# A change to a kernel

A Trainium2 kernel in raw Bass. Each change is traced through the code before it is run; then its result is given, and at the end why.

## The inputs

From the reference program:

~~~python
kernel_name = 'mk_vit_tower_d1_tok_img768_r4_a4e7ed'
~~~

The reference program's inputs, by name, type and shape:

~~~text
x: float32 [16, 3, 64, 64]
L0_tok_W0: float32 [64, 48]
L0_tok_b0: float32 [64]
L0_tok_W1: float32 [64, 192]
L0_tok_b1: float32 [64]
L0_tok_W2: float32 [64, 768]
L0_tok_b2: float32 [64]
L0_tok_Wf: float32 [192, 192]
L0_tok_bf: float32 [192]
L0_tok_idx0: int32 [4096]
L0_tok_idx1: int32 [1024]
L0_tok_idx2: int32 [256]
L0_attn_w_qkv: float32 [192, 576]
L0_attn_w_out: float32 [192, 192]
L0_attn_b_out: float32 [192]
L0_attn_ln_g: float32 [192]
L0_attn_ln_b: float32 [192]
L0_ffn_Wr: float32 [16, 192]
L0_ffn_W1: float32 [16, 192, 768]
L0_ffn_b1: float32 [16, 768]
L0_ffn_W2: float32 [16, 768, 192]
L0_ffn_b2: float32 [16, 192]
~~~

## The kernel

This version passes the check below. Parts that the changes do not touch are left out, as marked.

~~~python
import concourse.bass as bass
from concourse import mybir
from contextlib import ExitStack
def vit_tower(nc, x0, x1, x2, w0t, w1t, w2t, b012, wft, bf, idx0, idx1, idx2, w_qkv, w_out, b_out, ln_g, ln_b,
              wrt, ew1, eb1, ew2, eb2, c_ident, c_tri, c_interp1, c_interp2, c_iota, out):
    fp32, bf16, i32 = mybir.dt.float32, mybir.dt.bfloat16, mybir.dt.int32
    ALU, ACT, AX = mybir.AluOpType, mybir.ActivationFunctionType, mybir.AxisListType
    ds = bass.ds
    P = 128
    B, T, E = out.shape
    TT = T // P
    NT = B * TT
    GP = 16
    C0, C1, C2 = (a.shape[1] // B for a in (x0, x1, x2))
    T1, T2 = idx1.shape[0] // GP, idx2.shape[0] // GP
    EM = w0t.shape[1]
    KH = E // 2
    HD, HEADS = 16, E // 16
    U, HU = 4, HEADS // 4
    HH = HEADS // 2
    NPART = 3
# ... lines 22 to 28 stand in the diff
    PAIRS = TOPK * NT
    NTILE = PAIRS + NE - 1
    CG = 8
    EPS = 1e-5
    SCALE = 1.0 / HD ** 0.5
# ... lines 34 to 39 stand in the diff
    ctx = ExitStack()
    with ctx:
        def sb(name, shape, dt=fp32):
            return ctx.enter_context(nc.sbuf_tensor(name, shape, dt))
        def ps(name, shape):
# ... lines 45 to 48 left out
        ident16 = sb("ident16", [P, P], bf16)
        tri = sb("tri", [P, P])
        tri16 = sb("tri16", [P, P], bf16)
        ones16 = sb("ones16", [P, P], bf16)
# ... lines 53 to 68 stand in the diff
        bout_b = sb("bout_b", [P, E])
        lng_b = sb("lng_b", [P, E])
        lnb_b = sb("lnb_b", [P, E])
        i0 = sb("i0", [P, TT, GP], i32)
        i1 = sb("i1", [P, T1 * GP // P], i32)
        i2 = sb("i2", [P, T2 * GP // P], i32)
        n_shared, n_pixels = 17800, 5840
        shared = sb("shared", [P, n_shared])
        pixels = sb("pixels", [P, n_pixels])
        def carve(memory, size):
            at = [0]
            def part(shape, dt=fp32):
                n = 1
                for d in shape[1:]:
                    n *= d
                if dt == bf16:
                    n //= 2
                a = memory[0:shape[0], at[0]:at[0] + n]
                at[0] += n
                assert at[0] <= size
                if dt != fp32:
                    a = a.bitcast(dt)
                names = "abcd"[:len(shape) - 1]
                if len(shape) == 2:
                    return a
                return a.rearrange(f"p ({' '.join(names)}) -> p {' '.join(names)}",
                                   **dict(zip(names[1:], shape[2:])))
            return part
        early_pixels = carve(pixels, n_pixels)
        g2 = early_pixels([P, T2 * GP // P, B * C2])
# ... lines 99 to 110 stand in the diff
        rs1 = sb("rs1", [P, TT])
        var1 = sb("var1", [P, TT])
        xn1 = sb("xn1", [P, TT, E])
        x1T = sb("x1T", [KH, 2, T])
        early = carve(shared, n_shared)
        qk = early([KH, 2, NPART, 2, T], bf16)
        qkr = [early([KH, 2 * T]) for which in range(2)]
        qs = [early([KM, HEADS, T], bf16) for p in range(2)]
        ks = [early([KM, HEADS, T], bf16) for p in range(2)]
        v = [sb(f"v{p}", [P, TT, HEADS, 2 * HD]) for p in range(2)]
        negmax = sb("negmax", [P, TT, HEADS])
        nmr = sb("nmr", [P, 2, TT, HH])
# ... lines 123 to 128 stand in the diff
        onT = sb("onT", [KH, 2 * T])
        yb = sb("yb", [P, TT, E])
        st2 = sb("st2", [P, TT, 6])
        mv2 = sb("mv2", [P, TT, 2])
        rs2 = sb("rs2", [P, TT])
        var2 = sb("var2", [P, TT])
        yn = sb("yn", [P, TT, E])
        yg = sb("yg", [P, TT, E])
        yl = sb("yl", [P, TT, E])
# ... lines 138 to 141 left out
        xrow = sb("xrow", [P, NT, E])
        x2T = sb("x2T", [KH, 2 * T])
        lg = sb("lg", [P, NT, NE])
        x2c = sb("x2c", [P, TT, E])
        padrow = sb("padrow", [P, E])
        tokid_i = sb("tokid_i", [P, NT], i32)
        padid_i = sb("padid_i", [P, NTILE], i32)
        late = carve(shared, n_shared)
        onehot = carve(pixels, n_pixels)
# ... lines 151 to 185 left out
        w2b = [late([P, FC, E]) for p in range(2)]
        b2b = [late([P, E]) for p in range(2)]
        NB = 4
        xt = [late([P, E]) for b in range(NB)]
# ... lines 190 to 195 left out
        ysum = [late([P, E]) for b in range(NB)]
        CT, NC = 4, NT // 4
        pair1 = carve(shared, n_shared)([P, NT, E])
        BK = ps("BK", [P, 8, 512])
        S, ST, M0, M1 = BK[:, 0:HU, :], BK[:, HU:2 * HU, :], BK[:, 6, :], BK[:, 7, :]
# ... lines 201 to 219 stand in the diff
            step(-1, 1, True, True, False, False, False)
            step(0, 0, True, True, True, False, False)
            step(1, 1, True, True, True, True, False)
            step(2, 0, True, True, True, True, True)
            with eng.Fori(1, B // 2 - 2) as k:
                step(2 * k + 1, 1, True, True, True, True, True)
                step(2 * k + 2, 0, True, True, True, True, True)
            step(B - 3, (B - 3) % 2, True, True, True, True, True)
            step(B - 2, (B - 2) % 2, False, True, True, True, True)
            step(B - 1, (B - 1) % 2, False, False, True, True, True)
            step(B, B % 2, False, False, False, True, True)
            step(B + 1, (B + 1) % 2, False, False, False, False, True)
        def apart(eng):
            eng.wait_ge(s["ld_const"], n_const)
        def more(n):
            return not isinstance(n, int) or n + 1 < B
        def half(i, p):
            return (i - p) // 2
        def wait_prev(eng, which, count):
            if not (isinstance(count, int) and count <= 0):
                eng.wait_ge(which, count)
        def tile_at(k, n):
            return k + n // 4, n % 4
        def moe_loads(sp):
            sp.wait_ge(s["r_tab"], 1)
            def expert(t):
                return sp.value_load(tab[0:1, ds(t, 1)], min_val=0, max_val=NE - 1)
            def fresh(t):
                if isinstance(t, int) and t < 2:
                    return None
                return sp.value_load(r_new[0:1, ds(t, 1)], min_val=0, max_val=1)
            def first(t, p):
                e, new = expert(t), fresh(t)
                wait_prev(sp, s["m_s1"], t - 1)
                sp.dma_start(w1b[p][0:KH, :, :], ew1[ds(e, 1), :, :].rearrange("a (c p) f -> p (a c) f", p=KH),
                             cond=new) \
                    .then_inc(s[f"m_wa{p}"], 16)
                sp.dma_start(w1b[p][KH:KH + 1, 1, :], eb1[ds(e, 1), :], cond=new).then_inc(s[f"m_wa{p}"], 16)
            def second(t, p):
                e, new = expert(t), fresh(t)
                wait_prev(sp, s["m_s2"], t - 1)
                sp.dma_start(w2b[p][:, :, :], ew2[ds(e, 1), :, :].rearrange("a (c p) d -> p (a c) d", p=P),
# ... lines 262 to 264 left out
                sp.dma_start(b2b[p][:, :], eb2[ds(e, 1), :].rearrange("a d -> (a d)").partition_broadcast(P),
# ... lines 266 to 278 left out
            for c in range(NC):
                at = slice(c * CT, (c + 1) * CT)
# ... lines 281 to 288 left out
        def moe_tensor(pe):
            pe.wait_ge(s["r_cnt"], 1)
            f = r_cnt[:, :, :].rearrange("p t e -> p (t e)")
            nc.tensor.matmul(M0, tri16[:, :], f, start=True, stop=True).then_inc(s["pe_rank"], 1)
            nc.tensor.matmul(M1, ones16[:, :], f, start=True, stop=True).then_inc(s["pe_tot"], 1)
# ... lines 294 to 356 left out
        def moe_vector(dve):
# ... lines 358 to 367 left out
            dve.wait_ge(s["dve_lg"], B)
# ... lines 369 to 384 left out
            V.tensor_tensor(r_cnt[:, :, :], r_hot[0][:, :, :], r_hot[1][:, :, :], ALU.add).then_inc(s["r_cnt"], 1)
# ... lines 386 to 420 left out
            for c in range(PAIRS // CG):
                b, at = c % 2, slice(c * CG, (c + 1) * CG)
# ... lines 423 to 453 left out
            def biased(q, r):
# ... lines 455 to 458 left out
                V.tensor_tensor(ysum[r][:, :], Y[p], b2b[p][:, :], ALU.add).then_inc(s["m_y"], 1)
# ... lines 460 to 470 left out
            for c in range(NC):
                dve.wait_ge(s[f"ld_p{c}"], 32)
                for k, rows in ((0, xrow), (1, pair1)):
                    for t in range(c * CT, (c + 1) * CT):
                        last = V.scalar_tensor_tensor(hr[:, t, :], rows[:, t, :], r_gate[k][:, t:t + 1], hr[:, t, :],
                                                      ALU.mult, ALU.add)
# ... lines 477 to 479 left out
        def moe_gpsimd(pool):
            tok = r_id[:, :, :].rearrange("p k t -> p (k t)")
            for c in range(PAIRS // CG):
# ... lines 483 to 485 left out
                nc.gpsimd.tensor_tensor(oh_v[c % 2][:, :, :], oh_hi[c % 2][:, :, :],
                                        tok[:, c * CG:(c + 1) * CG].unsqueeze(2).to_broadcast([P, CG, NTILE]),
                                        ALU.mult).then_inc(s["oh_id"], 1)
            pool.wait_ge(s["r_meta"], 2)
            pool.wait_ge(s["ld_pad"], 16)
            pool.wait_ge(s["st_x2"], 16)
            def rows(t):
# ... lines 493 to 501 left out
            for t in range(NB):
                rows(t)
            for t in range(NTILE):
                if t + NB < NTILE:
                    rows(t + NB)
                place(t)
        @block.sync
        def _(sp):
            sp.dma_start(i0[:, :, :], idx0.rearrange("(c p g) -> p c g", c=TT, g=GP)).then_inc(s["ld_idx0"], 16)
            sp.dma_start(i2[:, :], idx2.rearrange("(p c) -> p c", p=P)).then_inc(s["ld_idx2"], 16)
# ... lines 512 to 521 stand in the diff
                (bout_b[:, :], b_out.partition_broadcast(P)), (lng_b[:, :], ln_g.partition_broadcast(P)),
                (lnb_b[:, :], ln_b.partition_broadcast(P)),
# ... lines 524 to 532 stand in the diff
                sp.wait_ge(s["act_nmT"], 2 * i + v + 1)
                sp.dma_start(qs[p][KS:KM, v * HH:(v + 1) * HH, :], nmT[:, v, :]).then_inc(s[f"ld_mx{v}"], 16)
            def st_qk(n, p, which):
                apart(sp)
                sp.wait_ge(s["pool_k3" if which else "pool_q3"], n + 1)
                sp.dma_start(qk_d[p, which].rearrange("b (c r) t -> r b c t", r=KH), qk[:, which, :, :, :]) \
                    .then_inc(s[f"st_qk{p}"], 16)
            def ld_qk(p, m, which):
                sp.wait_ge(s[f"st_qk{p}"], 32 * m + 16 * which + 16)
                src = qk_d[p, which]
                if which:
                    for at, part in enumerate(KPART):
                        sp.dma_start(ks[p][at * HD:(at + 1) * HD, :, :],
                                     src[part].rearrange("(d h) t -> d h t", d=HD)).then_inc(s[f"ld_qk{p}"], 16)
                    return
                at = 0
                for nq in range(NPART, 0, -1):
# ... lines 550 to 559 stand in the diff
                    a_mx(i, p, 0)
                if tb:
                    m = half(n, q)
                    st_qk(n, q, 0)
                    ld_qk(q, m, 0)
                    st_qk(n, q, 1)
                if att:
# ... lines 567 to 576 stand in the diff
            sp.dma_start(g1_d.rearrange("(p c) n -> p c n", p=P), g1r[:, :, :]).then_inc(s["st_g1"], 16)
# ... lines 578 to 584 stand in the diff
            moe_loads(sp)
# ... lines 586 to 627 stand in the diff
                for c in range(2):
                    for t in range(TT):
                        last = transpose(M0[0:KH, (c * TT + t) * P:(c * TT + t + 1) * P],
                                         xn1[:, t, c * KH:(c + 1) * KH], P)
                last.then_inc(s["pe_x1T"], 1)
            def f_qk(n, which, free, done):
                pe.wait_ge(free, n + 1)
                for h in range(2):
                    at = which * E + h * KH
                    for c in range(2):
                        last = nc.tensor.matmul(M0[0:KH, h * T:(h + 1) * T], wqkv[:, c, at:at + KH], x1T[:, c, :],
                                                start=(c == 0), stop=(c == 1))
                last.then_inc(done, 1)
            def f_v(n):
                pe.wait_ge(s["dve_k"], n + 1)
                for t in range(TT):
                    for c in range(2):
                        last = nc.tensor.matmul(M0[:, t * E:(t + 1) * E], x1T[:, c, t * P:(t + 1) * P],
                                                wqkv[:, c, 2 * E:3 * E], start=(c == 0), stop=(c == 1))
                last.then_inc(s["pe_v"], 1)
            def a_s(i, p, u):
                if u == 0:
                    pe.wait_ge(s[f"ld_qk{p}"], N_QK * half(i, p) + N_QK)
                wait_prev(pe, s["dve_max"], U * i + u)
                for t in range(TT):
                    for a in range(HU):
                        h = HU * u + a
                        last = nc.tensor.matmul(S[:, a, t * T:(t + 1) * T], qs[p][0:KS, h, t * P:(t + 1) * P],
                                                ks[p][0:KS, h, :], start=True, stop=True)
                last.then_inc(s["pe_s"], 1)
            def a_nmT(i, v):
# ... lines 659 to 663 left out
                last.then_inc(s["pe_nmT"], 1)
            def a_st(i, p, u):
                if u % 2 == 0:
                    pe.wait_ge(s[f"ld_mx{u // 2}"], 16 * (i + 1))
                wait_prev(pe, s["act_exp"], U * i + u)
                for t in range(TT):
                    for a in range(HU):
                        h = HU * u + a
                        last = nc.tensor.matmul(ST[:, a, t * T:(t + 1) * T], ks[p][:, h, t * P:(t + 1) * P],
                                                qs[p][:, h, :], start=True, stop=True)
                last.then_inc(s["pe_st"], 1)
            def a_pv(i, p, u):
                if u == 0:
                    pe.wait_ge(s["act_v"], i + 1)
                pe.wait_ge(s["act_exp"], U * i + u + 1)
                for t in range(TT):
                    for a in range(HU):
                        last = nc.tensor.matmul(M1[32 * a:32 * a + 32, 0:T], v[p][:, t, HU * u + a, :],
                                                pT[u % 2][:, a, t * T:(t + 1) * T],
                                                start=(t == 0), stop=(t == TT - 1))
                last.then_inc(s["pe_pv"], 1)
            def b_oT(j, t):
                if t == 0:
                    pe.wait_ge(s["act_oT"], U * j + U)
# ... lines 688 to 691 left out
                last.then_inc(s["pe_oT"], 1)
            def b_onT(j):
# ... lines 694 to 699 left out
                last.then_inc(s["pe_onT"], 1)
            def b_y(j):
                pe.wait_ge(s["act_onT"], j + 1)
                for t in range(TT):
                    for c in range(2):
                        last = nc.tensor.matmul(M1[:, t * E:(t + 1) * E],
                                                onT[:, (c * TT + t) * P:(c * TT + t + 1) * P], wo[:, c, :],
                                                start=(c == 0), stop=(c == 1))
                last.then_inc(s["pe_yat"], 1)
            def b_x2T(j):
# ... lines 710 to 714 left out
                last.then_inc(s["pe_x2T"], 1)
            def b_lg(j):
# ... lines 717 to 722 left out
                last.then_inc(s["pe_lg"], 1)
            def step(i, p, ta, tb, att, clo, fin):
                n2, n, j, j2 = i + 2, i + 1, i - 1, i - 2
                if att:
                    a_s(i, p, 0)
                if clo:
                    pe.wait_ge(s["act_oT"], U * j + 3)
# ... lines 730 to 734 left out
                if att:
# ... lines 736 to 738 left out
                if tb:
                    f_qk(n, 0, s["act_x1T"], s["pe_q"])
                if att:
# ... lines 742 to 745 left out
                if tb:
                    f_qk(n, 1, s["dve_q"], s["pe_k"])
                if att:
                    a_s(i, p, 3)
                if clo:
                    if att:
                        pe.wait_ge(s["act_nmT"], 2 * i + 1)
                    b_onT(j)
                if att:
                    a_st(i, p, 0)
# ... lines 756 to 762 stand in the diff
                if att:
                    pe.wait_ge(s["dve_yb"], j + 1) if clo else pe.wait_ge(s["act_nmT"], 2 * i + 1)
                    a_nmT(i, 1)
                    a_st(i, p, 1)
                if ta:
# ... lines 768 to 784 stand in the diff
                    elif clo:
                        pe.wait_ge(s["dve_yb"], j + 1)
                    b_x2T(j2)
                if att:
                    a_st(i, p, 2)
                if ta:
                    f_h(n2)
                if fin:
                    b_lg(j2)
                if att:
# ... lines 795 to 821 stand in the diff
                nc.scalar.activation(x1T[:, :, :].rearrange("p c t -> p (c t)"), M0[0:KH, :], ACT.Copy) \
                    .then_inc(s["act_x1T"], 1)
            def f_qk(n, p, which, scale, ready, done):
                act.wait_ge(ready, n + 1)
                if which == 0:
                    wait_prev(act, s[f"st_qk{1 - p}"], 32 * half(n + 1, 1 - p))
                nc.scalar.activation(qk[:, which, 0, :, :].rearrange("p h t -> p (h t)"), M0[0:KH, :], ACT.Copy,
                                     scale=scale).then_inc(done, 1)
            def f_qk2(n, which, ready, done):
                act.wait_ge(ready, n + 1)
                nc.scalar.activation(qk[:, which, 1, :, :].rearrange("p h t -> p (h t)"), qkr[which][:, :], ACT.Copy) \
                    .then_inc(done, 1)
            def f_v(n, p):
                act.wait_ge(s["pe_v"], n + 1)
                wait_prev(act, s["pe_pv"], U * (n - 1))
                nc.scalar.activation(v[p][:, :, :, 0:HD],
                                     M0[:, 0:TT * E].rearrange("p (t h d) -> p t h d", t=TT, d=HD), ACT.Copy) \
                    .then_inc(s["act_v"], 1)
            def a_nmT(i, v):
                act.wait_ge(s["pe_nmT"], 2 * i + v + 1)
                nc.scalar.activation(nmT[:, v, :], M1[0:NPART * HH, 0:T], ACT.Copy).then_inc(s["act_nmT"], 1)
            def a_exp(i, u):
                act.wait_ge(s["pe_st"], U * i + u + 1)
                wait_prev(act, s["pe_pv"], U * i + u - 1)
                nc.scalar.activation(pT[u % 2][:, :, :], ST[:, :, :], ACT.Exp).then_inc(s["act_exp"], 1)
            def a_oT(i, u):
                act.wait_ge(s["pe_pv"], U * i + u + 1)
                if u == 0:
                    wait_prev(act, s["pe_oT"], TT * i)
                nc.scalar.activation(oT[:, u, :], M1[0:HU * 32, 0:T], ACT.Copy).then_inc(s["act_oT"], 1)
            def b_onT(j):
                act.wait_ge(s["pe_onT"], j + 1)
                wait_prev(act, s["pe_yat"], j)
                nc.scalar.activation(onT[:, :], M1[0:KH, :], ACT.Copy).then_inc(s["act_onT"], 1)
            def b_x2T(j):
                act.wait_ge(s["pe_x2T"], j + 1)
                wait_prev(act, s["pe_lg"], j)
                nc.scalar.activation(x2T[:, :], M1[0:KH, :], ACT.Copy).then_inc(s["act_x2T"], 1)
            def step(i, p, ta, tb, att, clo, fin):
                n2, n, j, j2 = i + 2, i + 1, i - 1, i - 2
                if clo:
                    a_oT(j, 3)
                if tb:
                    f_x1T(n)
                    f_qk(n, 1 - p, 0, SCALE, s["pe_q"], s["act_q"])
                if att:
                    a_nmT(i, 0)
                if tb:
                    f_qk2(n, 0, s["dve_q"], s["act_q2"])
                    f_qk(n, 1 - p, 1, 1.0, s["pe_k"], s["act_k"])
# ... lines 872 to 875 left out
                if att:
# ... lines 877 to 879 left out
                if att:
                    a_nmT(i, 1)
                    a_exp(i, 1)
                if ta:
# ... lines 884 to 918 stand in the diff
                last.then_inc(done_st, 1)
                apart(dve)
                dve.wait_ge(done_st, n + 1)
                for t in range(TT):
                    last = nc.vector.bn_aggr(mv[:, t, :], st[:, t, :])
                last.then_inc(done_mv, 1)
            def normalize(dst, src, mv, rs):
                for t in range(TT):
                    last = nc.vector.tensor_scalar(dst(t), src(t), mv[:, t, 0:1], rs[:, t:t + 1],
                                                   ALU.subtract, ALU.mult)
                return last
# ... lines 930 to 936 stand in the diff
                dve.wait_ge(s["dve_h"], n + 1)
                wait_prev(dve, s["pool_rs1"], n)
                norm_stats(lambda t: hr[:, ds(TT * n + t, 1), :].rearrange("p a e -> p (a e)"),
                           st1, mv1, s["dve_st1"], s["dve_mv1"], n)
            def f_x1(n):
                dve.wait_ge(s["pool_rs1"], n + 1)
                wait_prev(dve, s["pe_x1T"], n)
                normalize(lambda t: xn1[:, t, :], lambda t: hr[:, ds(TT * n + t, 1), :].rearrange("p a e -> p (a e)"),
                          mv1, rs1).then_inc(s["dve_x1"], 1)
            def f_qk(n, which, scale, ready, done):
                dve.wait_ge(ready, n + 1)
                nc.vector.scalar_tensor_tensor(qkr[which][:, :], M0[0:KH, :], scale,
                                               qk[:, which, 0, :, :].rearrange("p h t -> p (h t)"),
                                               ALU.mult, ALU.subtract).then_inc(done, 1)
            def a_max(i, u):
                dve.wait_ge(s["pe_s"], U * i + u + 1)
# ... lines 953 to 957 left out
            def b_on(j, t):
                dve.wait_ge(s["pe_oT"], TT * j + t + 1)
                if t == 0:
                    wait_prev(dve, s["pe_onT"], j)
# ... lines 962 to 964 left out
                nc.vector.tensor_tensor(on[:, t, :, :], m[:, :, 0:HD],
                                        rden[:, t, :].unsqueeze(2).to_broadcast([P, HEADS, HD]), ALU.mult) \
                    .then_inc(s["dve_on"], 1)
            def b_yb(j):
                dve.wait_ge(s["pe_yat"], j + 1)
                nc.vector.tensor_tensor(yb[:, :, :], M1[:, 0:TT * E].rearrange("p (t e) -> p t e", e=E),
                                        bout_b[:, :].unsqueeze(1).to_broadcast([P, TT, E]), ALU.add) \
# ... lines 972 to 976 left out
            def b_yn(j):
                dve.wait_ge(s["pool_rs2"], j + 1)
                wait_prev(dve, s["pool_h2"], j)
                normalize(lambda t: yn[:, t, :], lambda t: yb[:, t, :], mv2, rs2).then_inc(s["dve_yn"], 1)
            def b_stats(j):
                apart(dve)
                dve.wait_ge(s["pool_h2"], j + 1)
                wait_prev(dve, s["pool_rs3"], j)
                norm_stats(lambda t: hr[:, ds(TT * j + t, 1), :].rearrange("p a e -> p (a e)"),
                           st3, mv3, s["dve_st3"], s["dve_mv3"], j)
            def b_x2(j):
                dve.wait_ge(s["pool_rs3"], j + 1)
                wait_prev(dve, s["pool_r"], j)
                wait_prev(dve, s["pe_x2T"], j)
                normalize(lambda t: x2c[:, t, :], lambda t: hr[:, ds(TT * j + t, 1), :].rearrange("p a e -> p (a e)"),
                          mv3, rs3).then_inc(s["dve_x2"], 1)
            def b_lg(j):
                dve.wait_ge(s["pe_lg"], j + 1)
                nc.vector.tensor_copy(lg[:, ds(TT * j, TT), :], M1[:, 0:TT * NE].rearrange("p (t e) -> p t e", e=NE)) \
                    .then_inc(s["dve_lg"], 1)
            def step(i, p, ta, tb, att, clo, fin):
                n2, n, j, j2 = i + 2, i + 1, i - 1, i - 2
# ... lines 999 to 1006 left out
                if tb:
                    f_qk(n, 0, SCALE, s["act_q"], s["dve_q"])
                if att:
                    a_max(i, 2)
                if tb:
                    f_qk(n, 1, 1.0, s["act_k"], s["dve_k"])
                if att:
# ... lines 1014 to 1022 left out
                if ta:
                    f_h(n2)
                if fin:
                    b_lg(j2)
                if ta:
                    f_hst(n2)
                if clo:
                    b_stats(j)
                if ta:
                    f_x1(n2)
# ... lines 1033 to 1035 left out
        def _(pool):
            nc.gpsimd.memset(mhalf[:, :], -0.5)
            nc.gpsimd.memset(epsc[:, :], EPS)
            nc.gpsimd.memset(padrow[:, :], 0.0).then_inc(s["pool_init"], 1)
            pool.wait_ge(s["pool_init"], 1)
            nc.gpsimd.iota(padid_i[:, :], [[P, NTILE]], base=FIRST + NTOK + 1, channel_multiplier=1) \
                .then_inc(s["pool_init"], 1)
            nc.gpsimd.iota(tokid_i[:, :], [[1, NT]], base=1, channel_multiplier=NT).then_inc(s["pool_init"], 1)
            pool.wait_ge(s["ld_idx2"], 16)
            for c in range(T2 * GP // P):
                nc.gpsimd.indirect_dma_start(g2[:, c, :], None, x2,
                                             bass.IndirectOffsetOnAxis(i2[:, c:c + 1], 0)).then_inc(s["ga2"], 16)
            pool.wait_ge(s["ld_idx1"], 16)
            for c in range(T1 * GP // P):
                nc.gpsimd.indirect_dma_start(g1r[:, c, :], None, x1,
                                             bass.IndirectOffsetOnAxis(i1[:, c:c + 1], 0)).then_inc(s["ga1"], 16)
            pool.wait_ge(s["ld_idx0"], 16)
            for c in range(TT):
                for g in range(GP):
                    nc.gpsimd.indirect_dma_start(g0[:, c, g, :], None, x0,
                                                 bass.IndirectOffsetOnAxis(i0[:, c, g:g + 1], 0)) \
                        .then_inc(s["ga0"], 16)
            pool.wait_ge(s["ga0"], 16 * TT * GP)
            pool.wait_ge(s["ld_g1"], 16)
# ... lines 1060 to 1066 stand in the diff
            def rsqrt(rs, mv, var, ready, free, added, done, n):
                pool.wait_ge(ready, n + 1)
                wait_prev(pool, free, n)
                nc.gpsimd.tensor_tensor(var[:, :], mv[:, :, 1], epsc[:, :], ALU.add).then_inc(added, 1)
# ... lines 1071 to 1077 left out
            def a_nm(i, v):
                pool.wait_ge(s["dve_max"], U * i + 2 * v + 2)
                wait_prev(pool, s["pe_nmT"], 2 * i)
                m, rest, at = negmax[:, :, v * HH:(v + 1) * HH], nmr[:, v, :, :], NPART * (2 * i + v)
                one = ones[:, 0:TT * HH].rearrange("p (t h) -> p t h", t=TT)
                nc.gpsimd.tensor_tensor(nm[:, v, :, 0, :], m, one, ALU.mult).then_inc(s["pool_nmp"], 1)
                pool.wait_ge(s["pool_nmp"], at + 1)
                nc.gpsimd.tensor_tensor(rest, m, nm[:, v, :, 0, :], ALU.subtract).then_inc(s["pool_nmp"], 1)
                pool.wait_ge(s["pool_nmp"], at + 2)
                nc.gpsimd.tensor_tensor(nm[:, v, :, 1, :], rest, one, ALU.mult).then_inc(s["pool_nmp"], 1)
                pool.wait_ge(s["pool_nmp"], at + 3)
                nc.gpsimd.tensor_tensor(nm[:, v, :, 2, :], rest, nm[:, v, :, 1, :], ALU.subtract) \
                    .then_inc(s["pool_nm"], 1)
            def step(i, p, ta, tb, att, clo, fin):
                n2, n, j, j2 = i + 2, i + 1, i - 1, i - 2
                if att:
# ... lines 1094 to 1096 left out
                if att:
# ... lines 1098 to 1100 left out
                if clo:
                    hj = hr[:, ds(TT * j, TT), :]
                    rsqrt(rs2, mv2, var2, s["dve_mv2"], s["dve_yn"], s["pool_var2"], s["pool_rs2"], j)
                    pool.wait_ge(s["dve_yn"], j + 1)
                    nc.gpsimd.tensor_tensor(yg[:, :, :], yn[:, :, :], lng_b[:, :].unsqueeze(1).to_broadcast([P, TT, E]),
                                            ALU.mult).then_inc(s["pool_ln"], 1)
                    pool.wait_ge(s["pool_ln"], 2 * j + 1)
                    nc.gpsimd.tensor_tensor(yl[:, :, :], yg[:, :, :], lnb_b[:, :].unsqueeze(1).to_broadcast([P, TT, E]),
                                            ALU.add).then_inc(s["pool_ln"], 1)
                    pool.wait_ge(s["pool_ln"], 2 * j + 2)
                    nc.gpsimd.tensor_tensor(hj, hj, yl[:, :, :], ALU.add).then_inc(s["pool_h2"], 1)
                    apart(pool)
                    pool.wait_ge(s["pool_h2"], j + 1)
                if fin:
                    hj2 = hr[:, ds(TT * j2, TT), :]
                    pool.wait_ge(s["dve_x2"], j2 + 1)
                    nc.gpsimd.tensor_copy(xrow[:, ds(TT * j2, TT), :], x2c[:, :, :])
                    nc.gpsimd.tensor_tensor(hj2, hj2, x2c[:, :, :], ALU.add).then_inc(s["pool_r"], 1)
                if ta:
                    rsqrt(rs1, mv1, var1, s["dve_mv1"], s["dve_x1"], s["pool_var1"], s["pool_rs1"], n2)
# ... lines 1121 to 1138 left out
def kernel(**inputs):
# ... lines 1140 to 1145 left out
    B, C, H, _ = x.shape
    T, P = 256, 128
# ... lines 1148 to 1176 left out
~~~

## The check

Each version is built for the chip and then run in the instruction-level simulator with its race detector on. The run must end, and the outputs must be finite and agree with the reference within bounds. A version can fail by a data race, a semaphore race, a deadlock, NaN or inf, wrong values, a read of memory that it has not written, or a refusal by the build. The simulator fills memory that was never written with NaN and refuses most reads of bytes that still belong to an earlier tile. The race detector takes semaphore waits and drains, with what follows from them, as order. Queue order serves between TensorE's matmuls and transposes, except in the row-tile case below; on another engine it does not order a compute instruction's write after an earlier compute instruction's read, whatever the distance. It also counts as data races, when nothing orders them, two engines on one PSUM bank and 32-partition quadrant, reads included; two matmuls from different row tiles of one tiling mode into one bank and quadrant; and two Pool instructions in which different Q7 cores both read or both write the same 16 partitions, the cores being counted from each operand's start partition. A wait on an engine's compute instruction covers its earlier compute instructions. Most reads of SBUF or PSUM bytes last written under another tensor's name are refused, padding included.

## Change 1, to the kernel above

~~~diff
--- before.py
+++ after.py
@@ -22,7 +22,10 @@
     QPART, KPART = (0, 1, 2, 0, 1, 0), (0, 0, 0, 1, 1, 2)
     KS = len(QPART) * HD
     KM = KS + NPART
-    NX1, NX2 = GP * C1 // KH, GP * C2 // KH
+    X0, X1, X2 = GP * C0, GP * C1, GP * C2
+    NX1, NX2 = X1 // KH, X2 // P
+    G1, B2 = GP // NX1, P // T2
+    assert X0 + T2 + T1 == P
     NE, _, FF = ew1.shape
     FC = FF // P
     TOPK = 2
@@ -34,6 +37,7 @@
     x2_d = nc.dram_tensor("x2_rows", ((NT + 1) * P, E), fp32).ap()
     g1_d = nc.dram_tensor("level1_patches", (idx1.shape[0], x1.shape[1]), fp32).ap()
     g2_d = nc.dram_tensor("level2_patches", (idx2.shape[0], x2.shape[1]), fp32).ap()
+    o2_d = nc.dram_tensor("level2_rows", (B * T2, E), fp32).ap()
     qk_d = nc.dram_tensor("qk_parts", (2, 2, NPART, E, T), bf16).ap()
     NTOK, FIRST = NT * P, NT * P + P
     pair_d = nc.dram_tensor("pair_rows", (FIRST + NTOK + NTILE * P, E), fp32).ap()
@@ -53,16 +57,18 @@
         ones = sb("ones", [P, P])
         mhalf = sb("mhalf", [P, TT])
         epsc = sb("epsc", [P, TT])
-        bd = sb("bd", [P, P])
-        rr = sb("rr", [P, T])
-        bd2 = sb("bd2", [P, EM])
-        rr2 = sb("rr2", [P, T])
+        w0s = sb("w0s", [X0, EM])
         w1s = sb("w1s", [KH, NX1, EM])
-        w2s = sb("w2s", [KH, NX2, EM])
-        bias01 = sb("bias01", [P, 1])
-        bias2 = sb("bias2", [EM, 1])
-        wfa = sb("wfa", [P, E])
-        wfb = sb("wfb", [EM + 1, E])
+        w2s = sb("w2s", [P, NX2, EM])
+        wf = sb("wf", [EM, 3, E])
+        bcol = sb("bcol", [EM, 3])
+        brep = sb("brep", [EM, 3, P])
+        bf_b = sb("bf_b", [P, E])
+        wT = sb("wT", [EM, X2 + X1 + X0])
+        w1f = sb("w1f", [KH, NX1, E])
+        w0f = sb("w0f", [X0, E])
+        hbias = sb("hbias", [P, E])
+        hl = sb("hl", [P, T])
         wqkv = sb("wqkv", [KH, 2, 3 * E])
         wo = sb("wo", [KH, 2, E])
         wr = sb("wr", [KH, 2, NE])
@@ -99,12 +105,8 @@
         g1r = early_pixels([P, T1 * GP // P, B * C1])
         g0 = early_pixels([P, TT, GP, B * C0])
         g1 = carve(pixels, n_pixels)([T1, GP, B * C1])
+        hrow = carve(pixels, n_pixels)([P, B, E])
         xs0 = sb("xs0", [P, TT, GP, C0])
-        xs1 = sb("xs1", [T1, GP, C1])
-        xs2 = [sb(f"xs2{p}", [T2, GP, C2]) for p in range(2)]
-        x12T = sb("x12T", [KH, NX1 * T1 + NX2 * T2])
-        y01 = sb("y01", [P, T])
-        y2 = sb("y2", [EM + 1, T])
         hr = sb("hr", [P, NT, E])
         st1 = sb("st1", [P, TT, 6])
         mv1 = sb("mv1", [P, TT, 2])
@@ -123,6 +125,14 @@
         nm = sb("nm", [P, 2, TT, NPART, HH], bf16)
         nmT = sb("nmT", [NPART * HH, 2, T], bf16)
         pT = [early([P, HU, 2 * T]) for p in range(2)]
+        x2r = early([P, B // B2, X2])
+        x2Ts = early([P, B // B2, NX2, P])
+        o2s = early([P, B // B2, E])
+        under_qs = carve(shared, n_shared)
+        under_qs([P, 5 * 2 * T])
+        g1t = under_qs([T1, B, X1])
+        x1Ts = under_qs([KH, B, NX1, T1])
+        w2f = sb("w2f", [P, NX2, E])
         oT = sb("oT", [HU * 32, U, T])
         rden = sb("rden", [P, TT, HEADS])
         on = sb("on", [P, TT, HEADS, HD])
@@ -201,19 +211,19 @@
         H = [BK[:, 2 * p:2 * p + 2, :].rearrange("p b n -> p (b n)")[:, 0:FF] for p in range(2)]
         XT = [BK[:, 4 + p, :] for p in range(2)]
         Y = [BK[:, 6 + p, 0:E] for p in range(2)]
-        names = ("ld_const ld_idx0 ld_idx1 ld_idx2 ga0 ga1 ga2 ld_w dve_init pool_init ld_pad pool_xs "
-                 "pe_xT pe_o12 pe_y pe_h pe_x1T pe_q pe_k pe_v pe_s pe_nmT pe_st pe_pv "
-                 "pe_oT pe_onT pe_yat pe_x2T pe_lg act_xT act_o12 act_y act_x1T act_q act_k act_nmT act_exp "
+        names = ("ld_const ld_idx0 ld_idx1 ld_idx2 ga0 ga1 ga2 dve_init pool_init ld_pad pool_xs "
+                 "pe_xT pe_h pe_x1T pe_q pe_k pe_v pe_s pe_nmT pe_st pe_pv "
+                 "pe_oT pe_onT pe_yat pe_x2T pe_lg act_xT act_x1T act_q act_k act_nmT act_exp "
                  "act_oT act_onT act_x2T dve_max pool_nmp pool_nm dve_on dve_rden dve_h dve_st1 dve_mv1 dve_x1 dve_q dve_k pool_q3 pool_k3 act_q2 act_k2 act_v "
                  "dve_yb dve_st2 dve_mv2 dve_yn dve_st3 dve_mv3 dve_x2 dve_lg pool_rs1 pool_rs2 pool_rs3 "
-                 "ld_xs20 ld_xs21 st_g2 st_g1 ld_g1 st_qk0 st_qk1 ld_qk0 ld_qk1 ld_mx0 ld_mx1 pool_var1 pool_var2 pool_var3 pool_ln pool_h2 pool_r "
+                 "pe_wT act_wT pe_wf act_wf dve_wf dve_g1 dve_b pe_x2T_ act_x2T_ pe_o2 act_o2 st_o2 ld_x2 ld_o2 pe_x1T_ act_x1T_ pe_o1 act_o1 st_g2 st_g1 ld_g1 st_qk0 st_qk1 ld_qk0 ld_qk1 ld_mx0 ld_mx1 pool_var1 pool_var2 pool_var3 pool_ln pool_h2 pool_r "
                  "r_dve r_ls r_exp r_cnt pe_rank pe_tot r_id r_tab r_meta oh_hi oh_lo oh_id oh_pe st_x2 "
                  "m_x0 m_x1 m_x2 m_x3 m_wa0 m_wa1 m_wb0 m_wb1 m_b0 m_b1 m_tr m_xT m_s1 m_gelu m_s2 m_y "
                  "m_sc0 m_sc1 m_sc2 m_sc3 ld_p0 ld_p1 ld_p2 ld_p3 ld_p4 ld_p5 ld_p6 ld_p7 c_first c_out "
                  "out_done").split()
         s = {n: sem(n) for n in names}
         N_QK = 16 * (NPART + len(KPART))
-        n_const = 16 * 16
+        n_const = 16 * 21
         block = ctx.enter_context(nc.Block())
         def over_images(eng, step):
             step(-2, 0, True, False, False, False, False)
@@ -512,10 +522,13 @@
             sp.dma_start(i1[:, :], idx1.rearrange("(p c) -> p c", p=P)).then_inc(s["ld_idx1"], 16)
             consts = [
                 (ident[:, :], c_ident), (tri[:, :], c_tri), (iota[:, :], c_iota),
+                (w0s[:, :], w0t),
                 (w1s[:, :, :], w1t.rearrange("(c p) e -> p c e", p=KH)),
-                (w2s[:, :, :], w2t.rearrange("(c p) e -> p c e", p=KH)),
-                (bias01[:, :], b012[0:P, :]), (bias2[:, :], b012[P:P + EM, :]),
-                (wfa[:, :], wft[0:P, :]), (wfb[0:EM, :], wft[P:E, :]), (wfb[EM:EM + 1, :], bf),
+                (w2s[:, :, :], w2t.rearrange("(c p) e -> p c e", p=P)),
+                *((bcol[:, l:l + 1], b012[l * EM:(l + 1) * EM, :]) for l in range(3)),
+                (wf[:, :, :], wft.rearrange("(l e) n -> e l n", l=3)),
+                (bf_b[:, :], bf.rearrange("a n -> (a n)").partition_broadcast(P)),
+                (hl[X0:X0 + T2, :], c_interp2), (hl[X0 + T2:P, :], c_interp1),
                 (wqkv[:, :, :], w_qkv.rearrange("(c p) n -> p c n", p=KH)),
                 (wo[:, :, :], w_out.rearrange("(c p) n -> p c n", p=KH)),
                 (wr[:, :, :], wrt.rearrange("(c p) n -> p c n", p=KH)),
@@ -524,9 +537,6 @@
             ]
             for dst, src in consts:
                 sp.dma_start(dst, src).then_inc(s["ld_const"], 16)
-            sp.wait_ge(s["dve_init"], 1)
-            for dst, src in ((bd[0:GP * C0, 0:EM], w0t), (rr[P - T1:P, :], c_interp1), (rr2[0:T2, :], c_interp2)):
-                sp.dma_start(dst, src).then_inc(s["ld_w"], 16)
             sp.wait_ge(s["pool_init"], 3)
             sp.dma_start(x2_d[NT * P:NT * P + P, :], padrow[:, :]).then_inc(s["ld_pad"], 16)
             def a_mx(i, p, v):
@@ -550,10 +560,6 @@
                     sp.dma_start(qs[p][at * HD:(at + nq) * HD, :, :],
                                  src[0:nq].rearrange("b (d h) t -> b d h t", d=HD)).then_inc(s[f"ld_qk{p}"], 16)
                     at += nq
-            def f_xs2(n, p):
-                wait_prev(sp, s["pe_xT"], n - 1)
-                sp.dma_start(xs2[p][:, :, :], g2_d.rearrange("(t g) (b c) -> b t g c", g=GP, c=C2)[ds(n, 1)]
-                             .rearrange("a t g c -> (a t) g c")).then_inc(s[f"ld_xs2{p}"], 16)
             def step(i, p, ta, tb, att, clo, fin):
                 n, q = i + 1, 1 - p
                 if att:
@@ -567,10 +573,6 @@
                     a_mx(i, p, 1)
                 if tb:
                     ld_qk(q, m, 1)
-                if att:
-                    sp.wait_ge(s["pe_st"], U * i + U)
-                if ta and more(i + 2):
-                    f_xs2(i + 3, q)
             sp.wait_ge(s["ga2"], 16 * (T2 * GP // P))
             sp.dma_start(g2_d.rearrange("(p c) n -> p c n", p=P), g2[:, :, :]).then_inc(s["st_g2"], 16)
             sp.wait_ge(s["ga1"], 16 * (T1 * GP // P))
@@ -578,7 +580,16 @@
             sp.wait_ge(s["st_g2"], 16)
             sp.wait_ge(s["st_g1"], 16)
             sp.dma_start(g1[:, :, :], g1_d.rearrange("(t g) n -> t g n", g=GP)).then_inc(s["ld_g1"], 16)
-            f_xs2(0, 0)
+            rows = g2_d.rearrange("(t g) (b c) -> b t g c", g=GP, c=C2)
+            for b in range(B):
+                at = b % B2 * T2
+                sp.dma_start(x2r[at:at + T2, b // B2, :].rearrange("t (g c) -> t g c", c=C2), rows[b]) \
+                    .then_inc(s["ld_x2"], 16)
+            sp.wait_ge(s["act_o2"], 1)
+            sp.dma_start(o2_d.rearrange("(k q) e -> q k e", q=P), o2s[:, :, :]).then_inc(s["st_o2"], 16)
+            sp.wait_ge(s["st_o2"], 16)
+            sp.wait_ge(s["dve_g1"], 1)
+            sp.dma_start(hrow[X0:X0 + T2, :, :], o2_d.rearrange("(b t) e -> t b e", t=T2)).then_inc(s["ld_o2"], 16)
             over_images(sp, step)
             sp.wait_ge(s["pool_r"], B)
             sp.dma_start(x2_d[0:NT * P, :].rearrange("(p t) e -> p t e", t=NT), xrow[:, :, :]).then_inc(s["st_x2"], 16)
@@ -586,42 +597,71 @@
         @block.tensor
         def _(pe):
             pe.wait_ge(s["ld_const"], n_const)
-            pe.wait_ge(s["ld_w"], 48)
             pe.wait_ge(s["dve_init"], 3)
             def transpose(dst, src, n):
                 return nc.tensor.matmul(dst, src, ident[0:n, 0:n], start=True, stop=True, is_transpose=True)
-            def f_xT(n, p):
+            def fold():
+                flat = BK[:, 0:2, :].rearrange("p b n -> p (b n)")
+                for c in range(NX2):
+                    transpose(flat[0:EM, c * P:(c + 1) * P], w2s[:, c, :], P)
+                for c in range(NX1):
+                    transpose(flat[0:EM, X2 + c * KH:X2 + (c + 1) * KH], w1s[:, c, :], KH)
+                transpose(flat[0:EM, X2 + X1:X2 + X1 + X0], w0s[:, :], X0).then_inc(s["pe_wT"], 1)
+                pe.wait_ge(s["act_wT"], 1)
+                for c in range(NX2):
+                    nc.tensor.matmul(BK[:, 2 + c // 2, c % 2 * E:(c % 2 + 1) * E], wT[:, c * P:(c + 1) * P], wf[:, 2, :],
+                                     start=True, stop=True)
+                for c in range(NX1):
+                    at = X2 + c * KH
+                    nc.tensor.matmul(BK[0:KH, 5, c * E:(c + 1) * E], wT[:, at:at + KH], wf[:, 1, :], start=True, stop=True)
+                nc.tensor.matmul(BK[0:X0, 6, 0:E], wT[:, X2 + X1:X2 + X1 + X0], wf[:, 0, :], start=True, stop=True)
+                pe.wait_ge(s["dve_b"], 1)
+                for l in range(3):
+                    last = nc.tensor.matmul(BK[:, 6, E:2 * E], brep[:, l, :], wf[:, l, :], start=(l == 0), stop=(l == 2))
+                last.then_inc(s["pe_wf"], 1)
+            def level2():
+                pe.wait_ge(s["ld_x2"], 16 * B)
+                for k in range(B // B2):
+                    for c in range(NX2):
+                        at = k * NX2 + c
+                        last = transpose(BK[:, at // 4, at % 4 * P:(at % 4 + 1) * P], x2r[:, k, c * P:(c + 1) * P], P)
+                last.then_inc(s["pe_x2T_"], 1)
+                pe.wait_ge(s["act_x2T_"], 1)
+                pe.wait_ge(s["act_wf"], 1)
+                pe.wait_ge(s["dve_wf"], 1)
+                for k in range(B // B2):
+                    for c in range(NX2):
+                        last = nc.tensor.matmul(BK[:, 7, k * E:(k + 1) * E], x2Ts[:, k, c, :], w2f[:, c, :],
+                                                start=(c == 0), stop=(c == NX2 - 1))
+                last.then_inc(s["pe_o2"], 1)
+            def level1():
+                pe.wait_ge(s["dve_g1"], 1)
+                for b in range(B):
+                    for c in range(NX1):
+                        at = b * NX1 + c
+                        last = transpose(BK[0:KH, at // 8, at % 8 * T1:(at % 8 + 1) * T1],
+                                         g1t[:, b, c * KH:(c + 1) * KH], T1)
+                last.then_inc(s["pe_x1T_"], 1)
+                pe.wait_ge(s["act_x1T_"], 1)
+                pe.wait_ge(s["act_o2"], 1)
+                for b in range(B):
+                    for c in range(NX1):
+                        last = nc.tensor.matmul(BK[P - T1:P, b // 2, b % 2 * E:(b % 2 + 1) * E], x1Ts[:, b, c, :],
+                                                w1f[:, c, :], start=(c == 0), stop=(c == NX1 - 1))
+                    if b % 2:
+                        last.then_inc(s["pe_o1"], 1)
+                pe.wait_ge(s["act_o1"], B // 2)
+                pe.wait_ge(s["dve_wf"], 2)
+                pe.wait_ge(s["ld_o2"], 16)
+            def f_xT(n):
                 for c in range(TT):
-                    transpose(M0[0:GP * C0, c * P:(c + 1) * P], xs0[:, c, :, :].rearrange("p g c -> p (g c)"), P)
-                f = xs1[:, :, :].rearrange("p g c -> p (g c)")
-                for c in range(NX1):
-                    transpose(M0[0:KH, T + c * T1:T + (c + 1) * T1], f[:, c * KH:(c + 1) * KH], T1)
-                f = xs2[p][:, :, :].rearrange("p g c -> p (g c)")
-                at = T + NX1 * T1
-                for c in range(NX2):
-                    last = transpose(M0[0:KH, at + c * T2:at + (c + 1) * T2], f[:, c * KH:(c + 1) * KH], T2)
+                    last = transpose(M0[0:X0, c * P:(c + 1) * P], xs0[:, c, :, :].rearrange("p g c -> p (g c)"), P)
                 last.then_inc(s["pe_xT"], 1)
-            def f_o12(n):
+            def f_h(n):
                 pe.wait_ge(s["act_xT"], n + 1)
-                for c in range(NX1):
-                    nc.tensor.matmul(M0[P - T1:P, 0:EM], x12T[:, c * T1:(c + 1) * T1], w1s[:, c, :],
-                                     start=(c == 0), stop=(c == NX1 - 1))
-                at = NX1 * T1
-                for c in range(NX2):
-                    last = nc.tensor.matmul(M0[0:T2, EM:2 * EM], x12T[:, at + c * T2:at + (c + 1) * T2],
-                                            w2s[:, c, :], start=(c == 0), stop=(c == NX2 - 1))
-                last.then_inc(s["pe_o12"], 1)
-            def f_y(n):
-                pe.wait_ge(s["act_o12"], n + 1)
-                nc.tensor.matmul(M0[:, 0:T], bd[:, :], rr[:, :], start=True, stop=True)
-                nc.tensor.matmul(M0[0:EM, T:2 * T], bd2[:, :], rr2[:, :], start=True, stop=True) \
-                    .then_inc(s["pe_y"], 1)
-            def f_h(n):
-                pe.wait_ge(s["act_y"], n + 1)
                 for c in range(TT):
-                    o = M0[:, c * E:(c + 1) * E]
-                    nc.tensor.matmul(o, y01[:, c * P:(c + 1) * P], wfa[:, :], start=True, stop=False)
-                    last = nc.tensor.matmul(o, y2[:, c * P:(c + 1) * P], wfb[:, :], start=False, stop=True)
+                    last = nc.tensor.matmul(M0[:, c * E:(c + 1) * E], hl[:, c * P:(c + 1) * P],
+                                            hrow[:, ds(n, 1), :].rearrange("p a e -> p (a e)"), start=True, stop=True)
                 last.then_inc(s["pe_h"], 1)
             def f_x1T(n):
                 pe.wait_ge(s["dve_x1"], n + 1)
@@ -756,7 +796,6 @@
                 if clo:
                     b_y(j)
                 if ta:
-                    pe.wait_ge(s[f"ld_xs2{p}"], 16 * half(n2, p) + 16)
                     pe.wait_ge(s["pool_xs"], n2 + 1)
                 if tb:
                     f_v(n)
@@ -768,17 +807,13 @@
                     if tb:
                         apart(pe)
                         pe.wait_ge(s["act_v"], n + 1)
-                    f_xT(n2, p)
+                    f_xT(n2)
                 if att:
                     pe.wait_ge(s["act_nmT"], 2 * i + 2)
                     a_pv(i, p, 0)
-                if ta:
-                    f_o12(n2)
                 if att:
                     pe.wait_ge(s["act_oT"], U * i + 1)
                     a_pv(i, p, 1)
-                if ta:
-                    f_y(n2)
                 if fin:
                     if att:
                         pe.wait_ge(s["act_oT"], U * i + 2)
@@ -795,27 +830,41 @@
                     a_st(i, p, 3)
                     pe.wait_ge(s["dve_lg"], j2 + 1) if fin else pe.wait_ge(s["act_oT"], U * i + 2)
                     a_pv(i, p, 2)
+            fold()
+            level2()
+            level1()
             over_images(pe, step)
             moe_tensor(pe)
         @block.scalar
         def _(act):
             act.wait_ge(s["ld_const"], n_const)
+            def copies():
+                act.wait_ge(s["pe_wT"], 1)
+                nc.scalar.activation(wT[:, :], BK[0:EM, 0:2, :].rearrange("p b n -> p (b n)")[:, 0:X2 + X1 + X0],
+                                     ACT.Copy).then_inc(s["act_wT"], 1)
+                act.wait_ge(s["pe_wf"], 1)
+                nc.scalar.activation(w2f[:, :, :].rearrange("p (b c) e -> p b c e", c=2),
+                                     BK[:, 2:5, 0:2 * E].rearrange("p b (c e) -> p b c e", e=E), ACT.Copy)
+                nc.scalar.activation(w1f[:, :, :], BK[0:KH, 5, 0:2 * E].rearrange("p (c e) -> p c e", e=E), ACT.Copy) \
+                    .then_inc(s["act_wf"], 1)
+                act.wait_ge(s["pe_x2T_"], 1)
+                nc.scalar.activation(x2Ts[:, :, :, :].rearrange("p k c t -> p (k c t)"),
+                                     BK[:, 0:3, :].rearrange("p b n -> p (b n)"), ACT.Copy).then_inc(s["act_x2T_"], 1)
+                act.wait_ge(s["pe_o2"], 1)
+                nc.scalar.activation(o2s[:, :, :], BK[:, 7, 0:2 * E].rearrange("p (k e) -> p k e", e=E), ACT.Copy) \
+                    .then_inc(s["act_o2"], 1)
+                act.wait_ge(s["pe_x1T_"], 1)
+                nc.scalar.activation(x1Ts[:, :, :, :].rearrange("p b c t -> p (b c t)"),
+                                     BK[0:KH, 0:4, :].rearrange("p b n -> p (b n)"), ACT.Copy).then_inc(s["act_x1T_"], 1)
+                for b in range(B // 2):
+                    act.wait_ge(s["pe_o1"], b + 1)
+                    nc.scalar.activation(hrow[P - T1:P, 2 * b:2 * b + 2, :],
+                                         BK[P - T1:P, b, 0:2 * E].rearrange("p (k e) -> p k e", e=E), ACT.Copy) \
+                        .then_inc(s["act_o1"], 1)
             def f_xT(n):
                 act.wait_ge(s["pe_xT"], n + 1)
-                wait_prev(act, s["pe_y"], n)
-                nc.scalar.activation(rr[0:GP * C0, :], M0[0:GP * C0, 0:T], ACT.Copy)
-                nc.scalar.activation(x12T[:, :], M0[0:KH, T:2 * T], ACT.Copy).then_inc(s["act_xT"], 1)
-            def f_o12(n):
-                act.wait_ge(s["pe_o12"], n + 1)
-                nc.scalar.activation(bd[P - T1:P, EM:2 * EM], M0[P - T1:P, 0:EM], ACT.Copy)
-                nc.scalar.activation(bd2[0:T2, :], M0[0:T2, EM:2 * EM], ACT.Copy) \
-                    .then_inc(s["act_o12"], 1)
-            def f_y(n):
-                act.wait_ge(s["pe_y"], n + 1)
                 wait_prev(act, s["pe_h"], n)
-                nc.scalar.activation(y01[:, :], M0[:, 0:T], ACT.Identity, bias=bias01[:, :])
-                nc.scalar.activation(y2[0:EM, :], M0[0:EM, T:2 * T], ACT.Identity, bias=bias2[:, :]) \
-                    .then_inc(s["act_y"], 1)
+                nc.scalar.activation(hl[0:X0, :], M0[0:X0, 0:T], ACT.Copy).then_inc(s["act_xT"], 1)
             def f_x1T(n):
                 act.wait_ge(s["pe_x1T"], n + 1)
                 wait_prev(act, s["pe_v"], n)
@@ -884,35 +933,41 @@
                     f_xT(n2)
                 if att:
                     a_oT(i, 0)
-                if ta:
-                    f_o12(n2)
                 if att:
                     a_oT(i, 1)
-                if ta:
-                    f_y(n2)
                 if fin:
                     b_x2T(j2)
                 if att:
                     a_exp(i, 2)
                     a_exp(i, 3)
                     a_oT(i, 2)
+            copies()
             over_images(act, step)
             moe_scalar(act)
         @block.vector
         def _(dve):
-            for a in (bd, rr, bd2):
-                nc.vector.memset(a[:, :], 0.0)
-            nc.vector.memset(rr2[:, :], 0.0).then_inc(s["dve_init"], 1)
+            nc.vector.memset(ones[:, :], 1.0).then_inc(s["dve_init"], 1)
             for p in range(2):
                 nc.vector.memset(v[p][:, :, :, :], 1.0)
                 nc.vector.memset(ks[p][KS:KM, :, :], 1.0)
-            nc.vector.memset(ones[:, :], 1.0)
-            nc.vector.memset(y2[EM:EM + 1, :], 1.0).then_inc(s["dve_init"], 1)
+            nc.vector.memset(ones16[:, :], 1.0).then_inc(s["dve_init"], 1)
             dve.wait_ge(s["dve_init"], 2)
             dve.wait_ge(s["ld_const"], n_const)
-            nc.vector.memset(ones16[:, :], 1.0)
+            for l in range(3):
+                last = nc.vector.tensor_scalar(brep[:, l, :], ones[0:EM, :], bcol[:, l:l + 1], None, ALU.mult)
+            last.then_inc(s["dve_b"], 1)
             nc.vector.tensor_copy(tri16[:, :], tri[:, :])
             nc.vector.tensor_copy(ident16[:, :], ident[:, :]).then_inc(s["dve_init"], 1)
+            dve.wait_ge(s["pe_wf"], 1)
+            nc.vector.tensor_tensor(hbias[:, :], BK[:, 6, E:2 * E], bf_b[:, :], ALU.add)
+            nc.vector.tensor_copy(w0f[:, :], BK[0:X0, 6, 0:E]).then_inc(s["dve_wf"], 1)
+            dve.wait_ge(s["ld_g1"], 16)
+            nc.vector.tensor_copy(g1t[:, :, :].rearrange("t b (g c) -> t b g c", c=C1),
+                                  g1[:, :, :].rearrange("t g (b c) -> t b g c", c=C1)).then_inc(s["dve_g1"], 1)
+            dve.wait_ge(s["dve_wf"], 1)
+            dve.wait_ge(s["dve_g1"], 1)
+            nc.vector.tensor_copy(hrow[0:X0, :, :], w0f[:, :].unsqueeze(1).to_broadcast([X0, B, E])) \
+                .then_inc(s["dve_wf"], 1)
             def norm_stats(src, st, mv, done_st, done_mv, n):
                 for t in range(TT):
                     last = nc.vector.bn_stats(st[:, t, :], src(t))
@@ -930,7 +985,8 @@
             def f_h(n):
                 dve.wait_ge(s["pe_h"], n + 1)
                 dst = hr[:, ds(TT * n, TT), :]
-                nc.vector.tensor_copy(dst, M0[:, 0:TT * E].rearrange("p (t e) -> p t e", e=E)) \
+                nc.vector.tensor_tensor(dst, M0[:, 0:TT * E].rearrange("p (t e) -> p t e", e=E),
+                                        hbias[:, :].unsqueeze(1).to_broadcast([P, TT, E]), ALU.add) \
                     .then_inc(s["dve_h"], 1)
             def f_hst(n):
                 apart(dve)
@@ -1060,7 +1116,6 @@
             pool.wait_ge(s["dve_init"], 3)
             def f_xs(n):
                 wait_prev(pool, s["pe_xT"], n)
-                nc.gpsimd.tensor_copy(xs1[:, :, :], g1[:, :, ds(n * C1, C1)])
                 nc.gpsimd.tensor_copy(xs0[:, :, :, :].rearrange("p t g c -> p (t g) c"),
                                       g0[:, :, :, ds(n * C0, C0)].rearrange("p t g c -> p (t g) c")) \
                     .then_inc(s["pool_xs"], 1)
~~~

### Trace

1. Hunks in order.
 - Shapes: X0, X1, X2, NX2 over P, and an assert that X0+T2+T1 is P.
 - DRAM: o2_d is added.
 - SBUF: the padded weight tensors go. w0s, wf, bcol, brep, bf_b, wT, w1f, w0f, hbias, hl and w2f arrive.
 - pixels: hrow is a new view. xs1, xs2, x12T, y01 and y2 go.
 - shared: x2r, x2Ts and o2s follow pT; g1t and x1Ts sit under qs/ks.
 - Semaphores: seven go, eighteen come. n_const changes from 16*16 to 16*21.
 - sync: the consts list changes, the ld_w loads and f_xs2 go, and x2r loads plus the o2 round trip come.
 - tensor: fold, level2, level1, a shorter f_xT and f_h.
 - scalar: copies(). vector: brep, hbias, w0f, g1t and hrow. gpsimd: the xs1 copy goes.

2. Sizes. HU banks for S and ST, with M0 at bank 6, give HU=3, HEADS=12, E=192, KH=96. EM=64 and T=256. The assert fits X0=48, T2=16, T1=64, so C0=3. C1=12 gives X1=192 and NX1=2; C2=48 gives X2=768 and NX2=6. B2=8. The copy of `BK[:, 0:3, :]` into x2Ts needs B//B2=2, so B=16, and the copy of `BK[0:KH, 0:4, :]` (2048 words) matches 16*2*64.

3. Do the carved views fit? In words, qk takes 0-1536, qkr 1536-2560, qs 2560-5632, ks 5632-8704, pT 8704-11776, x2r to 13312, x2Ts to 14848 and o2s to 15232. That is below 17800. under_qs skips 2560; g1t takes 2560-5632 and x1Ts 5632-7680. x1Ts overlies ks, but only on partitions 0-95. The memset `ks[p][KS:KM, :, :]` is on partitions 96-98, so the ones survive.

4. hrow is words 0-3072 of pixels, over g2, g1r and g1; g0 begins at 3072. Every hrow writer follows dve_g1, directly or through pe_o1, and dve_g1 follows ld_g1, which sp issues after `sp.wait_ge(s["st_g1"], 16)` and the st_g2 wait. The old contents have been read by then.

5. SBUF growth: removed tensors come to 4098 words and added ones to 4787, a growth of 689 words or 2756 bytes per partition. The total cannot be formed, since several allocations are in left-out lines. The semaphore list has about 140 names, below the 256 on the core, of which some are reserved.

6. The constant count. Old list: ident, tri, iota (3), w1s (4), w2s (5), bias01, bias2 (7), wfa and two wfb (10), wqkv, wo, wr (13), bout_b, lng_b, lnb_b (16). That is exactly the old 16*16, so no unseen increment is needed to explain it. If an unseen one existed, the old wait of 256 could have been met before some constant landed.

7. New list: ident, tri, iota are 3. w0s makes 4, w1s 5, w2s 6. `*((bcol[:, l:l + 1], ...) for l in range(3))` makes 9. wf makes 10, bf_b 11. The two hl slices make 13. wqkv, wo, wr make 16. bout_b, lng_b, lnb_b make 19. The list closes at the `]` directly after lnb_b.

8. Cross-check by difference: 16 minus bias01, bias2, wfa and two wfb is 11; plus w0s (1), bcol (3), wf (1), bf_b (1) and hl (2) is 19. The loop is `sp.dma_start(dst, src).then_inc(s["ld_const"], 16)`, so the semaphore tops out at 304.

9. Who waits for it? `n_const = 16 * 21` is 336. `pe.wait_ge(s["ld_const"], n_const)` is the first TensorE instruction, `act.wait_ge(s["ld_const"], n_const)` the first ScalarE one, and `dve.wait_ge(s["ld_const"], n_const)` stands before brep and the third dve_init increment. Could the removed ld_w loads supply the missing 32? They used their own semaphore and are gone. Nothing printed raises ld_const past 304, so all three engines stop. sp goes on through st_g2, st_g1, ld_g1 and the x2r loads, then stops at `sp.wait_ge(s["act_o2"], 1)`, which ScalarE never raises. Pool stops at `pool.wait_ge(s["dve_init"], 3)`, since only two increments happen. Every engine is then waiting.

10. Does anything go wrong before that stop? DVE memsets touch ones, v, the ks tails and ones16, with no other accessor yet. The g1 load onto g2/g1r follows both store waits. x2r is loaded from g2_d after st_g2, into `x2r[at:at + T2, b // B2, :]`: b=0 goes to partitions 0-15 of k=0, b=7 to 112-127, b=15 to 112-127 of k=1; all are disjoint. No race appears in this prefix.

11. Operand legality. fold's transposes end at column 1008 of two banks, and c=3 ends exactly at 512. The c=5 transpose ends at 768, then 864, 960 and 1008, with no crossing. Fold outputs: two of 192 in each of banks 2-4, two in bank 5, and two in bank 6 at columns 0-384. level1 writes at partitions 64-127. The ScalarE operands there start at 64; hl[48:64] and hrow[48:64] are written by DMA alone. No build refusal shows.

12. PSUM beyond the stop. level2 transposes with at=8..11 write bank 2 after waiting only for ld_x2. ScalarE reads `BK[:, 2:5, 0:2 * E]` for w2f after pe_wf, and PE waits for act_wf only after those transposes. The Trainium skill's PSUM page counts a TensorE write and a ScalarE read in one bank and quadrant as a collision, so this is a genuine race in the text. It lies behind the first TensorE wait, though, and is never reached.

13. Remaining places. In level1, bank reuse is guarded by act_x1T_ and act_o2. Bank 3 transposes follow the act_wf wait in level2. f_h reads hrow after `pe.wait_ge(s["act_o1"], B // 2)`, dve_wf 2 and ld_o2. hl[0:48] is rewritten after pe_h reaches n. These close.

14. Weighing: the missing 32 counts on ld_const block on every schedule, before any matmul. The bank 2 race ranks second because its instructions never issue; unseen SBUF totals are a small residue. The forecast is a hang, all engines waiting with ld_const at 304 of 336.

Verdict before the run: it deadlocks (chance of passing: 2 in 100).

### Result

The version deadlocked.

~~~text
DeadlockException: Deadlock detected!
simulate(): machine quiescent with 19 timeline(s) still parked — deadlock:
  core 0 I-100: parked on SemWait { wait: SyncWait { sync_type: semaphore, id: 172, ant_name: Some("act_o2"), wait_mode: sem_ge_imm, wait_value: Some(1), wait_reg: None }, receive_overhead_ns: 0 }
  core 0 I-2737: parked on SemWait { wait: SyncWait { sync_type: semaphore, id: 100, ant_name: Some("ld_const"), wait_mode: sem_ge_imm, wait_value: Some(336), wait_reg: None }, receive_overhead_ns: 4 }
  core 0 I-3271: parked on SemWait { wait: SyncWait { sync_type: semaphore, id: 100, ant_name: Some("ld_const"), wait_mode: sem_ge_imm, wait_value: Some(336), wait_reg: None }, receive_overhead_ns: 7 }
  core 0 I-4431: parked on SemWait { wait: SyncWait { sync_type: semaphore, id: 107, ant_name: Some("dve_init"), wait_mode: sem_ge_imm, wait_value: Some(3), wait_reg: None }, receive_overhead_ns: 35 }
[cut]
~~~

## Trying a fix

Steps 6 to 9 found this: `ld_const` is parked at 336 while the nineteen loads reach 304; `act_o2` at 1 and `dve_init` at 3 follow from it. The count needs 19. Step 12's bank 2 race needs the `act_wf` wait before level2's transposes. The message is cut.

~~~diff
--- before.py
+++ after.py
@@ -224,5 +224,5 @@
         s = {n: sem(n) for n in names}
         N_QK = 16 * (NPART + len(KPART))
-        n_const = 16 * 21
+        n_const = 16 * 19
         block = ctx.enter_context(nc.Block())
         def over_images(eng, step):
@@ -622,4 +622,5 @@
             def level2():
                 pe.wait_ge(s["ld_x2"], 16 * B)
+                pe.wait_ge(s["act_wf"], 1)
                 for k in range(B // B2):
                     for c in range(NX2):
@@ -628,5 +629,4 @@
                 last.then_inc(s["pe_x2T_"], 1)
                 pe.wait_ge(s["act_x2T_"], 1)
-                pe.wait_ge(s["act_wf"], 1)
                 pe.wait_ge(s["dve_wf"], 1)
                 for k in range(B // B2):
~~~

Nineteen loads now meet the constant wait exactly. The moved wait puts ScalarE's reads of banks 2 to 4 before level2's writes to bank 2; ScalarE raises `act_wf` after `pe_wf` alone, so no cycle arises. Dropping `f_xs2` and its `pe_st` wait leaves qs and ks reuse ordered through `pe_q` and `pool_q3`. The code behind the old stop has not yet run, so a hidden fault in a left-out line or in numerical agreement is the remaining risk, a modest one. Chance of passing: 85 in 100.

The patched version passed the check.

The run confirms that 304 meets the wait; the patched version was not run on a chip. The constant cures the hang. The moved wait was not tested alone, so its need rests on the code. It gives up any overlap of level2's transposes with ScalarE's `w2f` and `w1f` copies, though only the transposes into bank 2 need it. "After `pe_wf` alone" is inexact: ScalarE first waits for `ld_const` and `pe_wT`.

## Why change 1 failed

The rule is in the code: `wait_ge` on `ld_const` passes only if its loads add up to at least the count asked for. Before the change, sixteen loads stood against `16 * 16`, and the constant is written by hand, not taken from the length of `consts`. A chip would hang too, since no printed instruction supplies the missing 32 (not run on a chip).

The trace in hindsight. The forecast was right. Steps 7 to 9 decided it, and the waits that step 9 derived for sync and Pool are in the message. Step 6's recount of the old list holds, and the repaired constant, with which the run passes, bears out the count of the new one. Step 12's second fault is real by the code and the PSUM page, but was not reached in the failing version; the patched version does not have it. Step 5 could form no SBUF total, its other allocations being left out; the failing version was built and simulated, and the patched version fits too.

To carry over. When a change edits a list of loads that share one semaphore, expand every starred or generated entry, count the transfers, and compare the sum with the constant that the engines wait for. When new setup code reuses PSUM banks, check that the wait for the old bank's reader stands before the first new write.
